# A change to a kernel

A Trainium2 kernel in Tile for eight cores. Each change is traced through the code before it is run; then its result is given, and at the end why.

## The inputs

From the reference program:

~~~python
kernel_name = 'mk_adaln_d1_jaxref_r4_8ba7d6'
~~~

The reference program's inputs, by name, type and shape, before any split over the cores:

~~~text
L0_attn_x: bfloat16 [1, 4096, 256]
L0_attn_Wq: bfloat16 [256, 256]
L0_attn_Wk: bfloat16 [256, 256]
L0_attn_Wv: bfloat16 [256, 256]
L0_attn_Wo: bfloat16 [256, 256]
L0_ffn_ln_scale: bfloat16 [256]
L0_ffn_ln_bias: bfloat16 [256]
L0_ffn_attn_w: bfloat16 [256, 256]
L0_ffn_attn_b: bfloat16 [256]
L0_ffn_gate_w: bfloat16 [8, 256]
L0_ffn_w1: bfloat16 [8, 256, 1024]
L0_ffn_b1: bfloat16 [8, 1024]
L0_ffn_w2: bfloat16 [8, 1024, 256]
L0_ffn_b2: bfloat16 [8, 256]
L0_ffn_next_w: bfloat16 [256, 256]
L0_ffn_next_b: bfloat16 [256]
L0_c: bfloat16 [1, 256]
L0_wmod: bfloat16 [256, 1536]
~~~

## The kernel

This version passes the check below.

~~~python
import numpy as np
import ml_dtypes
import concourse.bass as bass
from concourse import mybir
FP32 = mybir.dt.float32
BF16 = mybir.dt.bfloat16
ALU = mybir.AluOpType
ACT = mybir.ActivationFunctionType
ENG = mybir.EngineType
AX = mybir.AxisListType
SHIFT = 48.0
DEN_MAX, DEN_MIN = 1e35, 1e-31
SCALE = 0.25
S, D, H, HD = 4096, 256, 16, 16
def input_shard_spec():
    return {}
def _consts():
    bf = ml_dtypes.bfloat16
    inv = 1.0 / 10000.0 ** (np.arange(0, HD, 2, dtype=np.float64) / HD)
    ang = np.arange(S, dtype=np.float64)[:, None] * inv[None, :]
    cos = np.repeat(np.cos(ang), 2, axis=1).T
    sin = np.repeat(np.sin(ang), 2, axis=1).T
    ktab = np.tile(np.concatenate([cos, sin], 0), (4, 1)).astype(np.float32)
    qtab = np.zeros((8, 128, 2, 512), np.float32)
    for i in range(8):
        qtab[i, :, 0] = np.tile(cos[:, i::8], (8, 1))
        qtab[i, :, 1] = np.tile(sin[:, i::8], (8, 1))
    ident = np.eye(128, dtype=np.float32)
    pk = np.zeros((128, 256), np.float32)
    qa = np.zeros((128, 256), np.float32)
    qb = np.zeros((128, 256), np.float32)
    for g2 in range(2):
        for g in range(4):
            base = g2 * 64 + g * 16
            col = g2 * 128 + g * 32
            for d in range(16):
                pk[base + d, col + d] = 1
                pk[base + d, col + 16 + d] = 1
                qa[base + d, col + d] = 1
                qb[base + d, col + 16 + d] = 1
                if d % 2 == 0:
                    qb[base + d + 1, col + d] = -1
                    qa[base + d + 1, col + 16 + d] = 1
                else:
                    qb[base + d - 1, col + d] = 1
                    qa[base + d - 1, col + 16 + d] = -1
    perm = np.concatenate([pk, qa, qb, ident], 1).astype(bf)
    mA = np.zeros((8, 128, 128), np.float32)
    mI = np.zeros((128, 18), np.float32)
    p = np.arange(128)
    for h in range(2):
        mI[64 * h : 64 * h + 16, 0:16] = np.eye(16)
        mI[64 * h : 64 * h + 32, 16] = 1
        mI[64 * h + 32 : 64 * h + 64, 17] = 1
        for i in range(8):
            for jj in range(16):
                mA[i, 64 * h + jj] = np.where(p > 8 * jj + i, -1e30, 0.0)
    mB = np.zeros((8, 128, 1024), np.float32)
    for i in range(8):
        mB[i] = np.where(np.arange(1024)[None, :] > 8 * p[:, None] + i, -1e30, 0.0)
    ei = np.zeros((128, 2, 128), np.float32)
    for t2 in range(2):
        for e4 in range(4):
            ei[t2 * 4 + e4, t2, e4 * 32 : e4 * 32 + 32] = 1
    return ktab, qtab, perm, mA.astype(bf), mI.astype(bf), mB.astype(bf), ei.astype(bf), ident
def _pack(segs):
    units, cur, room = [], [], 512
    for kt, lo, hi in segs:
        while lo < hi:
            n = min(room, hi - lo)
            cur.append((kt, lo, lo + n))
            lo += n
            room -= n
            if room == 0:
                units.append(cur)
                cur, room = [], 512
    if cur:
        units.append(cur)
    return units
UNITS_A = _pack([(kt, 16 * kt, 512) for kt in range(32)])
UNITS_B = _pack(
    [(kt, 16 * kt, 256) for kt in range(16)]
    + [(kt, max(256, 16 * kt), 384) for kt in range(24)]
    + [(kt, max(384, 16 * kt), 512) for kt in range(32)]
)
def kernel(tc, ins, outs):
    nc = tc.nc
    out = outs[0]
    x = ins["L0_attn_x"][0]
    ktab, qtab, perm, mA, mI, mB, ei, identf = _consts()
    ktab_d = nc.inline_tensor(ktab, name="ktab_c")
    qtab_d = nc.inline_tensor(qtab, name="qtab_c")
    perm_d = nc.inline_tensor(perm, name="perm_c")
    mA_d = nc.inline_tensor(mA, name="mask_a_c")
    mI_d = nc.inline_tensor(mI, name="mask_i_c")
    mB_d = nc.inline_tensor(mB, name="mask_b_c")
    ei_d = nc.inline_tensor(ei, name="ei_c")
    idf_d = nc.inline_tensor(identf, name="identf_c")
    with (
        tc.sbuf_pool(name="const", bufs=1) as cp,
        tc.sbuf_pool(name="work", bufs=2) as wp,
        tc.sbuf_pool(name="pbuf", bufs=8) as pp,
        tc.psum_pool(name="ps_s", bufs=2) as ps_s,
        tc.psum_pool(name="ps_o", bufs=1) as ps_o,
        tc.psum_pool(name="ps_m", bufs=2) as ps_m,
        tc.manual_schedule(engines={ENG.PE, ENG.Activation, ENG.DVE}),
    ):
        early_cm = tc.sbuf_pool(name="early", bufs=1)
        ep = early_cm.__enter__()
        def psm(dt=FP32):
            return ps_m.tile([128, 512 if dt == FP32 else 1024], dt, name="m", tag="m")
        perm_t = cp.tile([128, 896], BF16, name="perm_t")
        nc.sync.dma_start(out=perm_t[:], in_=perm_d[:, :])
        pid = nc.sync.partition_id()
        ident = perm_t[:, 768:896]
        cT = cp.tile([128, 2], BF16, name="cT")
        wk_n = ep.tile([128, 2, 256], BF16, name="wk_n", tag="wkn")
        wq_n = ep.tile([128, 2, 256], BF16, name="wq_n", tag="wqn")
        wv_n = ep.tile([128, 2, 256], BF16, name="wv_n", tag="wvn")
        wmod = ep.tile([128, 2, 1536], BF16, name="wmod")
        x_own = cp.tile([128, 4, 256], BF16, name="x_own")
        qt_t = ep.tile([128, 2, 512], FP32, name="qt_t")
        mA_t = cp.tile([128, 128], BF16, name="mA_t")
        mI_t = cp.tile([128, 18], BF16, name="mI_t")
        ei_t = cp.tile([128, 2, 128], BF16, name="ei_t")
        idf = cp.tile([128, 128], FP32, name="idf")
        w1 = cp.tile([128, 8, 2, 1024], BF16, name="w1")
        b1p = cp.tile([128, 1024], BF16, name="b1p")
        b2p = cp.tile([128, 256], BF16, name="b2p")
        nbp = cp.tile([128, 256], BF16, name="nbp")
        one0 = cp.tile([128, 128], BF16, name="one0")
        lnsc = cp.tile([128, 2], BF16, name="lnsc")
        lnbi = cp.tile([128, 2], BF16, name="lnbi")
        attb = cp.tile([128, 2], BF16, name="attb")
        def ldw(t, name, eng):
            eng.dma_start(out=t[:], in_=ins[name].rearrange("(k p) d -> p k d", p=128))
        xk = ep.tile([128, 4, 256], BF16, name="xk")
        ctk = ep.tile([128, 512], FP32, name="ctk")
        wm = ins["L0_wmod"].rearrange("(k p) d -> p k d", p=128)
        nc.sync.dma_start(
            out=xk[:],
            in_=x.rearrange("(c t p) d -> c p t d", c=8, p=128)[bass.ds(pid, 1)].rearrange("c p t d -> p (c t) d"),
        )
        warm = ep.tile([128, 512], BF16, name="warm")
        nc.vector.memset(warm[:], 0.0)
        wexp = ep.tile([128, 1], FP32, name="wexp")
        nc.scalar.activation(out=wexp[:], in_=warm[:, 0:1], func=ACT.Exp)
        ldw(wk_n, "L0_attn_Wk", nc.scalar)
        nc.scalar.dma_start(out=cT[:], in_=ins["L0_c"][0, :].rearrange("(k p) -> p k", p=128))
        nc.sync.dma_start(out=wmod[:, :, 0:512], in_=wm[:, :, 0:512])
        nc.sync.dma_start(
            out=x_own[:],
            in_=x.rearrange("(t p i) d -> i p t d", i=8, p=128)[bass.ds(pid, 1)].rearrange("i p t d -> p (i t) d"),
        )
        ldw(wq_n, "L0_attn_Wq", nc.sync)
        nc.sync.dma_start(out=ctk[:], in_=ktab_d[:, bass.ds(pid * 512, 512)])
        ldw(wv_n, "L0_attn_Wv", nc.sync)
        nc.sync.dma_start(out=qt_t[:], in_=qtab_d[bass.ds(pid, 1)].rearrange("i p a n -> p (i a) n"))
        nc.sync.dma_start(out=mI_t[:], in_=mI_d[:, :])
        nc.sync.dma_start(out=mA_t[:], in_=mA_d[bass.ds(pid, 1)].rearrange("i p n -> p (i n)"))
        def late_loads():
            nc.sync.dma_start(out=wmod[:, :, 512:1536], in_=wm[:, :, 512:1536])
            nc.sync.dma_start(out=idf[:], in_=idf_d[:, :])
            nc.sync.dma_start(out=ei_t[:], in_=ei_d[:, :, :])
            nc.sync.dma_start(out=b1p[0:8, :], in_=ins["L0_ffn_b1"][:, :])
            nc.sync.dma_start(out=b2p[0:8, :], in_=ins["L0_ffn_b2"][:, :])
            nc.sync.dma_start(out=nbp[0:1, :], in_=ins["L0_ffn_next_b"].rearrange("(o d) -> o d", o=1))
            for t, n in ((lnsc, "L0_ffn_ln_scale"), (lnbi, "L0_ffn_ln_bias"), (attb, "L0_ffn_attn_b")):
                nc.sync.dma_start(out=t[:], in_=ins[n].rearrange("(k p) -> p k", p=128))
        def load_w1():
            for e in range(8):
                nc.vector.memset(w1[:, e, 0, 0:1], 0.0)
                nc.sync.dma_start(out=w1[:, e], in_=ins["L0_ffn_w1"][e].rearrange("(k p) h -> p k h", p=128))
        nhalf = cp.tile([128, 8], FP32, name="nhalf")
        nc.gpsimd.memset(nhalf[:], -0.5)
        onec = cp.tile([128, 1], BF16, name="onec")
        nc.gpsimd.memset(onec[:], 1.0)
        zer = cp.tile([128, 128], BF16, name="zer")
        nc.gpsimd.memset(zer[:], 0.0)
        ex = cp.tile([128, 2], FP32, name="ex")
        sc = cp.tile([128, 2], BF16, name="sc")
        par = cp.tile([128, 2], FP32, name="par")
        modc = cp.tile([128, 4], FP32, name="modc")
        def silu():
            nc.scalar.activation(out=ex[:], in_=cT[:], func=ACT.Exp, scale=-1.0)
            nc.vector.tensor_scalar(out=ex[:], in0=ex[:], scalar1=1.0, scalar2=None, op0=ALU.add)
            nc.vector.reciprocal(out=ex[:], in_=ex[:])
            nc.vector.tensor_mul(sc[:], cT[:], ex[:])
        def mod_cols():
            mps = ps_o.tile([128, 512], FP32, name="mps", tag="ot0")
            for m in range(4):
                for k in range(2):
                    nc.tensor.matmul(
                        mps[:, m : m + 1], lhsT=wmod[:, k, 128 * m : 128 * m + 128], rhs=sc[:, k : k + 1],
                        start=(k == 0), stop=(k == 1),
                    )
            nc.scalar.copy(out=modc[:, 0:2], in_=mps[:, 0:2])
            nc.scalar.activation(out=modc[:, 2:4], in_=mps[:, 2:4], func=ACT.Identity, bias=1.0)
        WK = ep.tile([128, 2, 512], BF16, name="WK")
        WQA = ep.tile([128, 2, 512], BF16, name="WQA")
        WQB = ep.tile([128, 2, 512], BF16, name="WQB")
        WV = ep.tile([128, 2, 256], BF16, name="WV")
        def wprep(dst, src, po, n, banks):
            for dk in range(2):
                for hf in range(2):
                    nc.tensor.matmul(
                        banks[dk][:, hf * n : hf * n + n], lhsT=src[:, hf, 128 * dk : 128 * dk + 128],
                        rhs=perm_t[:, po : po + n], start=True, stop=True,
                    )
            for dk in range(2):
                nc.scalar.copy(out=dst[:, dk, :], in_=banks[dk][:, 0 : 2 * n])
        def sbanks():
            sp = ps_s.tile([128, 2, 512], FP32, name="sp", tag="sp")
            return [sp[:, 0, :], sp[:, 1, :]]
        def rstd(mv, nt, name, pool):
            ve = pool.tile([128, nt], FP32, name="ve_" + name, tag=f"ve{nt}")
            rs = pool.tile([128, nt], FP32, name="rs_" + name, tag=f"rs{nt}")
            nc.vector.tensor_scalar(out=ve[:], in0=mv[:, :, 1], scalar1=1e-5, scalar2=None, op0=ALU.add)
            nc.gpsimd.tensor_tensor(out=rs[:], in0=ve[:], in1=nhalf[:, 0:nt], op=ALU.pow)
            return rs
        Z = {}
        def normed(src, name, key):
            st = wp.tile([128, 4, 6], FP32, name="st_" + name, tag="st4")
            mv = wp.tile([128, 4, 2], FP32, name="mv_" + name, tag="mv4")
            for t in range(2):
                nc.vector.bn_stats(out=st[:, t, :], in_=src[:, t, :])
            yield
            for t in range(2, 4):
                nc.vector.bn_stats(out=st[:, t, :], in_=src[:, t, :])
            for t in range(4):
                nc.vector.bn_aggr(out=mv[:, t, :], in_=st[:, t, :])
            rs = rstd(mv, 4, name, wp)
            yield
            z = ep.tile([128, 4, 256], BF16, name="z_" + name, tag="z4", bufs=3)
            Z[key] = z
            for t in range(4):
                nc.vector.tensor_scalar(
                    out=z[:, t, :], in0=src[:, t, :], scalar1=mv[:, t, 0:1], scalar2=rs[:, t : t + 1],
                    op0=ALU.subtract, op1=ALU.mult,
                )
                if t % 2:
                    yield
        def step(g):
            if g is not None:
                next(g, None)
        hTk = [ep.tile([128, 512], BF16, name=f"hTk{k}") for k in range(2)]
        hTo = [ep.tile([128, 512], BF16, name=f"hTo{k}") for k in range(2)]
        def transp(z, acc=False):
            if acc:
                ps = [ps_o.tile([128, 1024], BF16, name=f"zt{k}", tag=f"ot{k}") for k in range(2)]
            else:
                ps = [psm(BF16) for _ in range(2)]
            for t in range(4):
                for dk in range(2):
                    nc.tensor.transpose(
                        ps[dk][:, t * 128 : t * 128 + 128], z[:, t, 128 * dk : 128 * dk + 128], ident
                    )
            return ps
        def modulate(ps, dst):
            nc.scalar.activation(
                out=dst[0][:], in_=ps[0][:, 0:512], func=ACT.Identity, scale=modc[:, 2:3], bias=modc[:, 0:1]
            )
            nc.vector.tensor_scalar(
                out=dst[1][:], in0=ps[1][:, 0:512], scalar1=modc[:, 3:4], scalar2=modc[:, 1:2], op0=ALU.mult, op1=ALU.add
            )
        KG = [cp.tile([128, 8, 512], BF16, name=f"KG{G}") for G in range(4)]
        VG = [cp.tile([128, 8, 4, 8, 17], BF16, name=f"VG{h}") for h in range(2)]
        KS = [ep.tile([128, 512], BF16, name=f"KS{G}") for G in range(4)]
        VS = [ep.tile([128, 4, 8, 17], BF16, name=f"VS{h}") for h in range(2)]
        QT = [cp.tile([128, 2, 512], BF16, name=f"QT{G}", tag=f"QT{G}") for G in range(4)]
        def kproj(G):
            ps = psm()
            for dk in range(2):
                nc.tensor.matmul(
                    ps[:], lhsT=WK[:, dk, 128 * G : 128 * G + 128], rhs=hTk[dk][:], start=(dk == 0), stop=(dk == 1)
                )
            nc.vector.tensor_tensor(out=KS[G][:], in0=ps[:], in1=ctk[:], op=ALU.mult)
        def vproj(h, act=False):
            ps = psm()
            for t in range(4):
                for dk in range(2):
                    nc.tensor.matmul(
                        ps[:, t * 128 : t * 128 + 128], lhsT=hTk[dk][:, 128 * t : 128 * t + 128],
                        rhs=WV[:, dk, 128 * h : 128 * h + 128], start=(dk == 0), stop=(dk == 1),
                    )
            copy = nc.scalar.copy if act else nc.vector.tensor_copy
            copy(out=VS[h][:, :, :, 0:16], in_=ps[:].rearrange("p (t h d) -> p t h d", t=4, h=8))
        def share(g):
            moves = [(KG[G][:], KS[G][:]) for G in (2 * g, 2 * g + 1)]
            moves.append(
                (VG[g][:].rearrange("p c t h d -> p c (t h d)"), VS[g][:].rearrange("p t h d -> p (t h d)"))
            )
            with tc.collective(
                replica_groups=[list(range(8))], shared_outs=[m[0] for m in moves], sems=len(moves)
            ) as cc:
                incs = [
                    cc.remote_dma_broadcast_einops(dst, src, remote_sem=sem, repeat="R p f -> S p R f")
                    for sem, (dst, src) in zip(cc.sems, moves)
                ]
                for sem, inc, (dst, _) in zip(cc.sems, incs, moves):
                    cc.wait_inc(sem, inc, acquire=[dst])
        def qproj(G):
            ts = []
            for k, w in enumerate((WQA, WQB)):
                ps = psm()
                for dk in range(2):
                    nc.tensor.matmul(
                        ps[:], lhsT=w[:, dk, 128 * G : 128 * G + 128], rhs=hTo[dk][:], start=(dk == 0), stop=(dk == 1)
                    )
                tt = ep.tile([128, 512], FP32, name="tq", tag=f"tq{k}")
                nc.vector.tensor_tensor(out=tt[:], in0=ps[:], in1=qt_t[:, k, :], op=ALU.mult)
                ts.append(tt)
                yield
            tq = ep.tile([128, 512], BF16, name="tqs", tag="tqs")
            nc.vector.tensor_tensor(out=tq[:], in0=ts[0][:], in1=ts[1][:], op=ALU.add)
            for k in range(2):
                nc.vector.tensor_scalar(
                    out=QT[G][:, k, :], in0=tq[:], scalar1=par[:, k : k + 1], scalar2=None, op0=ALU.mult
                )
            yield
        for h in range(2):
            nc.gpsimd.memset(VS[h][:, :, :, 16:17], 1.0)
        nk, no = normed(xk, "xk", "k"), normed(x_own, "own", "own")
        def warm_up(n):
            ps = ps_s.tile([128, 2, 512], FP32, name="sp", tag="sp")
            for _ in range(n):
                nc.tensor.matmul(ps[:, 0, :], lhsT=warm[:, 0:128], rhs=warm[:], start=True, stop=True)
        warm_up(6)
        wprep(WK, wk_n, 0, 256, sbanks())
        warm_up(4)
        step(nk)
        step(nk)
        silu()
        step(nk)
        step(nk)
        mod_cols()
        wprep(WQA, wq_n, 256, 256, sbanks())
        warm_up(3)
        zk = transp(Z["k"])
        step(no)
        modulate(zk, hTk)
        step(no)
        wprep(WQB, wq_n, 512, 256, sbanks())
        kproj(0)
        step(no)
        step(no)
        kproj(1)
        warm_up(3)
        modulate(transp(Z["own"], acc=True), hTo)
        nc.vector.tensor_copy(out=par[:], in_=mI_t[:, 16:18])
        for _ in qproj(0):
            pass
        wprep(WV, wv_n, 768, 128, sbanks())
        vproj(0, act=True)
        q1 = qproj(1)
        next(q1)
        share(0)
        for t in (b1p, b2p, nbp, one0):
            nc.gpsimd.memset(t[:], 0.0)
        nc.gpsimd.memset(one0[0:1, :], 1.0)
        late_loads()
        GA = cp.tile([128, 256], FP32, name="GA")
        SB = cp.tile([128, 256], FP32, name="SB")
        CB1 = cp.tile([128, 256], FP32, name="CB1")
        GB = cp.tile([128, 256], FP32, name="GB")
        WOP = cp.tile([128, 2, 256], BF16, name="WOP")
        WA = cp.tile([128, 2, 256], BF16, name="WA")
        WN = cp.tile([128, 2, 256], BF16, name="WN")
        def bg_mod():
            scb = ep.tile([128, 2, 128], BF16, name="scb")
            nc.vector.tensor_copy(out=scb[:], in_=sc[:].unsqueeze(2).to_broadcast([128, 2, 128]))
            tmp = ep.tile([128, 2, 256], FP32, name="gtmp", tag="tq1")
            for i, (d0, d1) in enumerate(((GA, SB), (CB1, GB))):
                ps = psm()
                for k in range(2):
                    nc.tensor.matmul(
                        ps[:], lhsT=scb[:, k, :], rhs=wmod[:, k, 512 + 512 * i : 1024 + 512 * i],
                        start=(k == 0), stop=(k == 1),
                    )
                for j, d in enumerate((d0, d1)):
                    src = ps[:, 256 * j : 256 * j + 256]
                    if d is SB:
                        nc.vector.tensor_copy(out=d[:], in_=src)
                    elif d is CB1:
                        nc.vector.tensor_scalar(out=d[:], in0=src, scalar1=1.0, scalar2=None, op0=ALU.add)
                    else:
                        nc.vector.tensor_scalar(
                            out=tmp[:, 0, :], in0=src, scalar1=0.0, scalar2=2.0, op0=ALU.is_ge, op1=ALU.mult
                        )
                        nc.vector.tensor_scalar(
                            out=tmp[:, 1, :], in0=src, scalar1=-1.0, scalar2=None, op0=ALU.mult
                        )
                        nc.vector.tensor_tensor(out=tmp[:, 1, :], in0=tmp[:, 1, :], in1=src, op=ALU.max)
                        nc.vector.tensor_scalar(
                            out=tmp[:, 1, :], in0=tmp[:, 1, :], scalar1=0.25, scalar2=None, op0=ALU.max
                        )
                        nc.vector.scalar_tensor_tensor(
                            out=d[:], in0=tmp[:, 0, :], scalar=-1.0, in1=tmp[:, 1, :], op0=ALU.add, op1=ALU.mult
                        )
                yield
        def bg_wt(dst, src, gain):
            ps = psm(BF16)
            for k in range(2):
                for hf in range(2):
                    nc.tensor.transpose(
                        ps[:, k * 256 + hf * 128 : k * 256 + hf * 128 + 128], src[:, hf, 128 * k : 128 * k + 128], ident
                    )
            for k in range(2):
                if gain is None:
                    nc.vector.tensor_copy(out=dst[:, k, :], in_=ps[:, 256 * k : 256 * k + 256])
                else:
                    nc.vector.tensor_tensor(out=dst[:, k, :], in0=ps[:, 256 * k : 256 * k + 256], in1=gain[:], op=ALU.mult)
            yield
        attb32 = cp.tile([128, 2], FP32, name="attb32")
        lnsc32 = cp.tile([128, 2], FP32, name="lnsc32")
        avg = cp.tile([128, 128], BF16, name="avg")
        nc.gpsimd.memset(avg[:], 1.0 / 256)
        def bg_wa(src):
            nc.vector.tensor_copy(out=lnsc32[:], in_=lnsc[:])
            nc.vector.tensor_copy(out=attb32[:], in_=attb[:])
            ps = psm(BF16)
            for k in range(2):
                for hf in range(2):
                    nc.tensor.transpose(
                        ps[:, k * 256 + hf * 128 : k * 256 + hf * 128 + 128], src[:, hf, 128 * k : 128 * k + 128], ident
                    )
            wt = ep.tile([128, 2, 256], BF16, name="wa_t", tag="tqs")
            nc.vector.tensor_copy(out=wt[:].rearrange("p k n -> p (k n)"), in_=ps[:, 0:512])
            ws = ep.tile([128, 2, 256], BF16, name="wa_s", tag="tq0")
            for k in range(2):
                nc.vector.tensor_scalar(
                    out=ws[:, k, :], in0=wt[:, k, :], scalar1=lnsc32[:, k : k + 1], scalar2=None, op0=ALU.mult
                )
            yield
            pm = psm()
            for k in range(2):
                nc.tensor.matmul(pm[:, 0:256], lhsT=avg[:], rhs=ws[:, k, :], start=(k == 0), stop=(k == 1))
            for m in range(2):
                for k in range(2):
                    nc.tensor.matmul(
                        pm[:, 256 + m : 257 + m], lhsT=wt[:, k, 128 * m : 128 * m + 128], rhs=lnbi[:, k : k + 1],
                        start=(k == 0), stop=(k == 1),
                    )
            for k in range(2):
                nc.vector.tensor_tensor(out=WA[:, k, :], in0=ws[:, k, :], in1=pm[:, 0:256], op=ALU.subtract)
            nc.vector.tensor_tensor(out=attb32[:], in0=attb32[:], in1=pm[:, 256:258], op=ALU.add)
            yield
        def bg_all():
            kproj(2)
            yield
            kproj(3)
            yield
            vproj(1)
            share(1)
            load_w1()
            wo_n = ep.tile([128, 2, 256], BF16, name="wo_n", tag="wkn")
            wa_n = ep.tile([128, 2, 256], BF16, name="wa_n", tag="wqn")
            wn_n = ep.tile([128, 2, 256], BF16, name="wn_n", tag="wvn")
            ldw(wo_n, "L0_attn_Wo", nc.sync)
            ldw(wa_n, "L0_ffn_attn_w", nc.sync)
            ldw(wn_n, "L0_ffn_next_w", nc.sync)
            yield
            for G in (2, 3):
                yield from qproj(G)
            yield from bg_mod()
            yield from bg_wt(WOP, wo_n, GA)
            yield from bg_wa(wa_n)
            yield from bg_wt(WN, wn_n, None)
        def to_late():
            early_cm.__exit__(None, None, None)
            late_cm = tc.sbuf_pool(name="late", bufs=1, reuse_waits="tile")
            lp = late_cm.__enter__()
            late.append(late_cm)
            late.append(lp)
            w2 = lp.tile([128, 8, 8, 256], BF16, name="w2")
            late.append(w2)
            for e in range(8):
                nc.sync.dma_start(out=w2[:, e], in_=ins["L0_ffn_w2"][e].rearrange("(k p) d -> p k d", p=128))
            ready.append(1)
        late = []
        ready = []
        OD = [cp.tile([128, 512], FP32, name=f"OD{G}", tag=f"OD{G}") for G in range(4)]
        bgq = []
        clock = [0]
        HEAVY = 101
        def add_bg(g):
            bgq.append([clock[0] + 1, g, False])
        def bg(heavy=True):
            for ent in bgq:
                if ent[0] <= clock[0] and (heavy or not ent[2]):
                    try:
                        d = next(ent[1]) or 0
                        ent[2] = d >= 100
                        ent[0] = clock[0] + d % 100
                        return True
                    except StopIteration:
                        bgq.remove(ent)
                        return bg(heavy)
            return False
        def scores(unit, G, pr):
            sp = ps_s.tile([128, 2, 512], FP32, name="sp", tag="sp")
            off = 0
            offs = []
            for kt, lo, hi in unit:
                n = hi - lo
                c, kk = kt // 4, kt % 4
                diag = lo == 16 * kt
                for hh in range(2):
                    r = slice(64 * hh, 64 * hh + 64)
                    nc.tensor.matmul(
                        sp[:, hh, off : off + n], lhsT=KG[G][r, c, 128 * kk : 128 * kk + 128], rhs=QT[G][r, pr, lo:hi],
                        start=True, stop=not diag, skip_group_check=True,
                    )
                if diag:
                    for hh in range(2):
                        r = slice(64 * hh, 64 * hh + 64)
                        nc.tensor.matmul(
                            sp[:, hh, off : off + 16], lhsT=mA_t[r, :], rhs=mI_t[r, 0:16],
                            start=False, stop=True, skip_group_check=True,
                        )
                offs.append((kt, off, lo, hi))
                off += n
            pt = pp.tile([128, 2, 512], BF16, name="pt", tag="pt")
            nc.scalar.activation(out=pt[:, :, 0:off], in_=sp[:, :, 0:off], func=ACT.Exp, scale=SCALE, bias=-SHIFT)
            return (G, pr, offs, pt)
        def pv(ot, item):
            for n_i in range(len(item[0][2])):
                for G, pr, offs, pt in item:
                    kt, off, lo, hi = offs[n_i]
                    c, kk = kt // 4, kt % 4
                    for hh in range(2):
                        g = pr + 2 * hh
                        nc.tensor.matmul(
                            ot[G][32 * g : 32 * g + 17, lo:hi], lhsT=VG[G // 2][:, c, kk, 4 * (G % 2) + g, :],
                            rhs=pt[:, hh, off : off + hi - lo], start=False, stop=(kt == 31), skip_group_check=True,
                        )
        OT = {}
        pend = []
        def flush(hook):
            it = pend.pop(0)
            G = it[0][0]
            if G not in OT:
                OT[G] = ps_o.tile([128, 512], FP32, name=f"ot{G}", tag=f"ot{G % 2}")
                nc.tensor.matmul(
                    OT[G][:], lhsT=zer[:], rhs=QT[0][:, 0, :], start=True, stop=False, skip_group_check=True
                )
            pv(OT, it)
            for kt, off, lo, hi in it[0][2]:
                if kt % 8 == 7 and lo // 128 == kt // 8:
                    t = kt // 8
                    nc.vector.tensor_copy(out=OD[G][:, 128 * t : 128 * t + 128], in_=OT[G][:, 128 * t : 128 * t + 128])
                    hook(G, t)
        def run_pass(units, groups, rate, hook, acc=0.0):
            for unit in units:
                for G in groups:
                    clock[0] += 1
                    a = scores(unit, G, 0)
                    while len(pend) >= (2 if clock[0] > 6 else 3):
                        flush(hook)
                    for _ in q1:
                        pass
                    acc += rate
                    if acc >= 2:
                        bg(False)
                    b = scores(unit, G, 1)
                    if acc >= 1:
                        acc = min(acc, 2) - 1
                        bg()
                    pend.append([a, b])
        add_bg(bg_all())
        run_pass(UNITS_A, (0, 1), 0.55, lambda G, t: None, acc=-2.0)
        X2 = [cp.tile([128, 256], FP32, name=f"X2_{t}", tag=f"X2_{t}") for t in range(4)]
        XA = [[cp.tile([128, 128], BF16, name=f"XA_{t}_{k}") for k in range(2)] for t in range(4)]
        lim = cp.tile([128, 8], FP32, name="lim")
        def post(t, fast=False):
            pt = psm()
            for G in range(4):
                nc.tensor.transpose(pt[:, 128 * G : 128 * G + 128], OD[G][:, 128 * t : 128 * t + 128], idf[:])
            ov = pt[:].rearrange("p (h d) -> p h d", d=32)
            rec = wp.tile([128, 16], FP32, name="rec")
            nc.vector.tensor_scalar(
                out=rec[:], in0=ov[:, :, 16], scalar1=DEN_MIN, scalar2=DEN_MAX, op0=ALU.max, op1=ALU.min
            )
            nc.vector.reciprocal(out=rec[:], in_=rec[:])
            on = wp.tile([128, 16, 16], BF16, name="on")
            nc.vector.tensor_tensor(
                out=on[:], in0=ov[:, :, 0:16], in1=rec[:].unsqueeze(2).to_broadcast([128, 16, 16]), op=ALU.mult
            )
            nc.vector.tensor_reduce(out=lim[:, t : t + 1], in_=ov[:, :, 16], axis=AX.X, op=ALU.max)
            nc.vector.tensor_reduce(out=lim[:, 4 + t : 5 + t], in_=ov[:, :, 16], axis=AX.X, op=ALU.min)
            yield 2
            yield from post_rest(t, on, fast)
        def post_rest(t, on, fast):
            p2 = psm(BF16)
            onf = on[:].rearrange("p h d -> p (h d)")
            for k in range(2):
                nc.tensor.transpose(p2[:, 128 * k : 128 * k + 128], onf[:, 128 * k : 128 * k + 128], ident)
            onT = wp.tile([128, 256], BF16, name="onT")
            nc.vector.tensor_copy(out=onT[:], in_=p2[:, 0:256])
            yield 1
            p3 = psm()
            for k in range(2):
                nc.tensor.matmul(
                    p3[:, 0:256], lhsT=onT[:, 128 * k : 128 * k + 128], rhs=WOP[:, k, :], start=(k == 0), stop=(k == 1)
                )
            nc.vector.tensor_tensor(out=X2[t][:], in0=p3[:, 0:256], in1=x_own[:, t, :], op=ALU.add)
            st = wp.tile([128, 6], FP32, name="st1", tag="st1")
            mv = wp.tile([128, 1, 2], FP32, name="mv1", tag="mv1")
            nc.vector.bn_stats(out=st[:], in_=X2[t][:])
            nc.vector.bn_aggr(out=mv[:, 0, :], in_=st[:])
            rs = rstd(mv, 1, f"a{t}", wp)
            y = wp.tile([128, 256], FP32, name="y")
            nc.vector.scalar_tensor_tensor(
                out=y[:], in0=X2[t][:], scalar=mv[:, 0, 0:1], in1=CB1[:], op0=ALU.subtract, op1=ALU.mult
            )
            flb = wp.tile([128, 256], BF16, name="flb")
            nc.vector.scalar_tensor_tensor(
                out=flb[:], in0=y[:], scalar=rs[:, 0:1], in1=SB[:], op0=ALU.mult, op1=ALU.add
            )
            st2 = wp.tile([128, 6], FP32, name="st2", tag="st1")
            mv2 = wp.tile([128, 1, 2], FP32, name="mv2", tag="mv1")
            nc.vector.bn_stats(out=st2[:], in_=flb[:])
            nc.vector.bn_aggr(out=mv2[:, 0, :], in_=st2[:])
            rs2 = rstd(mv2, 1, f"b{t}", wp)
            yield 2
            p4 = psm(BF16)
            for k in range(2):
                nc.tensor.transpose(p4[:, 128 * k : 128 * k + 128], flb[:, 128 * k : 128 * k + 128], ident)
            flT = wp.tile([128, 256], BF16, name="flT")
            if fast:
                nc.scalar.copy(out=flT[:], in_=p4[:, 0:256])
            else:
                nc.vector.tensor_copy(out=flT[:], in_=p4[:, 0:256])
            yield 1
            p5 = psm()
            for k in range(2):
                nc.tensor.matmul(
                    p5[:, 0:256], lhsT=flT[:, 128 * k : 128 * k + 128], rhs=WA[:, k, :], start=(k == 0), stop=(k == 1)
                )
            xa = wp.tile([128, 256], BF16, name="xa")
            nc.vector.scalar_tensor_tensor(
                out=xa[:], in0=p5[:, 0:256], scalar=rs2[:, 0:1], in1=flb[:], op0=ALU.mult, op1=ALU.add
            )
            yield 1
            p6 = [psm(BF16) for _ in range(2)]
            for k in range(2):
                nc.tensor.transpose(p6[k][:, 0:128], xa[:, 128 * k : 128 * k + 128], ident)
            for m in range(2):
                if fast and m == 0:
                    nc.scalar.activation(
                        out=XA[t][m][:], in_=p6[m][:, 0:128], func=ACT.Identity,
                        bias=attb32[:, m : m + 1],
                    )
                else:
                    nc.vector.tensor_scalar(
                        out=XA[t][m][:], in0=p6[m][:, 0:128], scalar1=attb32[:, m : m + 1],
                        scalar2=None, op0=ALU.add,
                    )
            yield HEAVY
        posts = []
        HP = [None] * 4
        def ffn1_mm(t, mh, o_all, ms=range(4)):
            e0 = 4 * (t % 2)
            for mm in ms:
                m = mh * 4 + mm
                o = o_all[:, 128 * mm : 128 * mm + 128]
                nc.tensor.matmul(
                    o, lhsT=b1p[:, 128 * m : 128 * m + 128], rhs=ei_t[:, t % 2, :], start=True, stop=False,
                    skip_group_check=True,
                )
                for e in range(4):
                    for k in range(2):
                        nc.tensor.matmul(
                            o[:, 32 * e : 32 * e + 32], lhsT=w1[:, e0 + e, k, 128 * m : 128 * m + 128],
                            rhs=XA[t][k][:, 32 * e : 32 * e + 32], start=False, stop=(k == 1), skip_group_check=True,
                        )
        def pre_ffn(t):
            yield from post(t)
            while not ready:
                yield 1
            HP[t] = late[1].tile([128, 2, 512], FP32, name=f"HP{t}", tag=f"HP{t}")
            for mh in range(2):
                ps = psm()
                ffn1_mm(t, mh, ps, (0, 1))
                if (t, mh) == (2, 1):
                    nc.vector.tensor_copy(out=HP[t][:, mh, 0:256], in_=ps[:, 0:256])
                    return
                yield HEAVY
                ffn1_mm(t, mh, ps, (2, 3))
                nc.vector.tensor_copy(out=HP[t][:, mh, :], in_=ps[:])
                yield HEAVY
        def hook(G, t):
            if G == 3:
                g = pre_ffn(t) if t < 3 else post(t, fast=True)
                if t < 3:
                    add_bg(g)
                posts.append(g)
        while bgq:
            bg()
        to_late()
        run_pass(UNITS_B, (2, 3), 2.0, hook)
        while pend:
            flush(hook)
        late_cm, lp, w2 = late
        obA = lp.tile([128, 272], BF16, name="obA")
        ob = [obA[:, 0:256]] + [lp.tile([128, 256], BF16, name=f"ob{t}", tag=f"ob{t}")[:] for t in (1, 2, 3)]
        evA = lp.tile([128, 8, 272], BF16, name="evA")
        def ffn(t, lp=lp, w2=w2, ob=ob, act=False, spare=None, direct=False):
            hg = lp.tile([128, 8, 128], BF16, name="hg", tag="hg", bufs=3)
            e0 = 4 * (t % 2)
            hv = hg[:].rearrange("p m n -> p (m n)")
            def bank(dt=FP32, half=0):
                if spare is not None and dt == FP32:
                    return spare[:, 256 * half : 256 * half + 256]
                return ps_o.tile([128, 512 if dt == FP32 else 1024], dt, name="ox", tag=f"ot{t % 2}")
            if spare is not None:
                src = [HP[t][:, 0, :], HP[t][:, 1, 0:256], spare[:, 256:512]]
                ffn1_mm(t, 1, spare, (2, 3))
                yield
            elif HP[t] is not None:
                src = [HP[t][:, mh, :] for mh in range(2)]
            else:
                sp = ps_s.tile([128, 2, 512], FP32, name="sp", tag="sp")
                src = [sp[:, 0, :], psm()[:]]
                ffn1_mm(t, 0, src[0])
                yield
            for mh in range(2):
                nc.scalar.activation(
                    out=hv[:, 512 * mh : 512 * mh + (512 if len(src) == 2 or mh == 0 else 256)], in_=src[mh], func=ACT.Gelu
                )
                if len(src) == 3 and mh == 1:
                    nc.scalar.activation(out=hv[:, 768:1024], in_=src[2], func=ACT.Gelu)
                yield
                if HP[t] is None and mh == 0:
                    ffn1_mm(t, 1, src[1])
                    yield
            p6 = bank()
            copy = nc.scalar.copy if act else nc.vector.tensor_copy
            eoT = wp.tile([128, 256], BF16, name="eoT")
            for k in range(2 if direct else 0):
                nc.tensor.matmul(
                    p6[:, 128 * k : 128 * k + 128], lhsT=b2p[:, 128 * k : 128 * k + 128], rhs=ei_t[:, t % 2, :],
                    start=(k == 0), stop=False, skip_group_check=True,
                )
            if not direct:
                nc.tensor.matmul(
                    p6[:, 0:256], lhsT=ei_t[:, t % 2, :], rhs=b2p[:], start=True, stop=False, skip_group_check=True
                )
            yield
            for ms in (range(3), range(3, 5), range(5, 8)):
                for m in ms:
                    for e in range(4):
                        hge = hg[:, m, 32 * e : 32 * e + 32]
                        for k in range(2 if direct else 0):
                            nc.tensor.matmul(
                                p6[:, 128 * k + 32 * e : 128 * k + 32 * e + 32],
                                lhsT=w2[:, e0 + e, m, 128 * k : 128 * k + 128], rhs=hge,
                                start=False, stop=(m == 7), skip_group_check=True,
                            )
                        if not direct:
                            nc.tensor.matmul(
                                p6[32 * e : 32 * e + 32, 0:256], lhsT=hge, rhs=w2[:, e0 + e, m, :],
                                start=False, stop=(m == 7), skip_group_check=True,
                            )
                if ms[0] < 5:
                    yield
            if direct:
                copy(out=eoT[:], in_=p6[:, 0:256])
            else:
                eo = wp.tile([128, 256], BF16, name="eo")
                copy(out=eo[:], in_=p6[:, 0:256])
                yield
                p7 = bank(BF16)
                for k in range(2):
                    nc.tensor.transpose(p7[:, 128 * k : 128 * k + 128], eo[:, 128 * k : 128 * k + 128], ident)
                copy(out=eoT[:], in_=p7[:, 0:256])
            yield
            p8 = bank(half=1)
            nc.tensor.matmul(p8[:, 0:256], lhsT=one0[:], rhs=nbp[:], start=True, stop=False)
            for k in range(2):
                nc.tensor.matmul(
                    p8[:, 0:256], lhsT=eoT[:, 128 * k : 128 * k + 128], rhs=WN[:, k, :], start=False, stop=(k == 1)
                )
            ge = wp.tile([128, 256], FP32, name="ge")
            nc.scalar.activation(out=ge[:], in_=p8[:, 0:256], func=ACT.Gelu)
            yield
            nc.vector.tensor_tensor(out=ge[:], in0=ge[:], in1=GB[:], op=ALU.mult)
            yield
            nc.vector.tensor_tensor(out=ob[t], in0=ge[:], in1=X2[t][:], op=ALU.add)
            yield
        def gather(*moves, late=()):
            with tc.collective(
                replica_groups=[list(range(8))], shared_outs=[m[0] for m in moves], sems=len(moves)
            ) as cc:
                incs = [
                    cc.remote_dma_broadcast_einops(dst, src, remote_sem=sem, repeat="R p f -> S p R f")
                    for sem, (dst, src, _) in zip(cc.sems, moves)
                ]
                for sem, inc, (dst, _, _) in zip(cc.sems, incs, moves):
                    cc.wait_inc(sem, inc, acquire=[dst])
            for _, _, rows in moves:
                for t, e in rows:
                    (nc.scalar if t in late else nc.sync).dma_start(
                        out=out[0, 1024 * t : 1024 * t + 1024, :].rearrange("(p i) d -> p i d", i=8), in_=e
                    )
        def drain(n):
            while bgq and n:
                clock[0] += 4
                bg()
                n -= 1
        def unsafe_columns():
            u = wp.tile([128, 8], FP32, name="unsafe")
            nc.gpsimd.tensor_scalar(out=u[:, 0:4], in0=lim[:, 0:4], scalar1=DEN_MAX, scalar2=None, op0=ALU.is_gt)
            nc.gpsimd.tensor_scalar(out=u[:, 4:8], in0=lim[:, 4:8], scalar1=DEN_MIN, scalar2=None, op0=ALU.is_lt)
            nc.gpsimd.tensor_copy(out=obA[:, 256:264], in_=u[:])
            nc.gpsimd.tensor_copy(out=obA[:, 264:272], in_=u[:])
        def unsafe_sum():
            ub = wp.tile([128, 1], BF16, name="ub")
            ui = wp.tile([1, 1], mybir.dt.int32, name="ui")
            nc.vector.tensor_reduce(out=ub[:], in_=evA[:, :, 256:272], axis=AX.XY, op=ALU.max)
            pu = psm()
            nc.tensor.matmul(pu[0:1, 0:1], lhsT=ub[:], rhs=onec[:], start=True, stop=True)
            nc.vector.tensor_scalar(out=ui[:], in0=pu[0:1, 0:1], scalar1=1.0, scalar2=None, op0=ALU.min)
            return ui
        dm = ps_s.tile([128, 2, 512], FP32, name="sp", tag="sp")
        def keep_warm(n):
            for _ in range(n):
                nc.tensor.matmul(
                    dm[:, 0, :], lhsT=zer[:], rhs=QT[0][:, 0, :], start=True, stop=True, skip_group_check=True
                )
        p3 = posts[3]
        f0, f1 = [ffn(t, act=True) for t in range(2)]
        f2 = ffn(2, act=True, spare=dm[:, 1, :])
        f3 = ffn(3, act=True, direct=True)
        def go(*gens):
            for g in gens:
                next(g, None)
        keep_warm(1)
        go(p3)
        drain(100)
        go(f0, f0, f1, f1)
        go(f0, f2, f0)
        go(p3)
        go(f2, f0)
        go(p3)
        go(f0)
        unsafe_columns()
        go(f2)
        go(f1, f1, f1, f0, f1)
        go(f0)
        go(p3)
        go(f2, f1, f2)
        go(f0, f0)
        go(p3)
        go(f1, f2, f1)
        go(p3)
        go(f2)
        go(f3, f3)
        go(f1, f2)
        go(f3, f3, f3, f2, f2)
        go(f2, f3, f3, f3, f3, f3, f3)
        ev = [evA[:, :, 0:256]]
        ev += [lp.tile([128, 8, 256], BF16, name=f"ev{t}", tag=g)[:] for t, g in ((1, "ev1"), (2, "HP0"), (3, "HP1"))]
        gather(
            (evA[:], obA[:], [(0, ev[0])]), *((ev[t], ob[t], [(t, ev[t])]) for t in (1, 2, 3)), late=(2,)
        )
        ui = unsafe_sum()
        unsafe = nc.values_load(ui[0:1, 0:1], min_val=0, max_val=1)
        late_cm.__exit__(None, None, None)
        with tc.If(unsafe > 0), tc.sbuf_pool(name="exact", bufs=1) as xp:
            w2x = xp.tile([128, 8, 8, 256], BF16, name="w2x")
            for e in range(8):
                nc.sync.dma_start(out=w2x[:, e], in_=ins["L0_ffn_w2"][e].rearrange("(k p) d -> p k d", p=128))
            mB_t = xp.tile([128, 2, 512], BF16, name="mB_t")
            nc.sync.dma_start(
                out=mB_t[:], in_=mB_d[bass.ds(pid, 1)].rearrange("i p (a n) -> p (i a) n", a=2)
            )
            def exact_heads(t):
                onx = xp.tile([128, 16, 16], BF16, name="onx", tag="onx", bufs=2)
                for h in range(16):
                    G, g = divmod(h, 4)
                    r = slice(64 * (g // 2), 64 * (g // 2) + 64)
                    lq = QT[G][r, g % 2, 128 * t : 128 * t + 128]
                    mx = xp.tile([128, 4], FP32, name="mx", tag="mx", bufs=2)
                    nm = xp.tile([128, 1], FP32, name="nm", tag="nm", bufs=2)
                    def masked(j):
                        sp = ps_s.tile([128, 2, 512], FP32, name="sp", tag="sp")
                        for k in range(2):
                            nc.tensor.matmul(
                                sp[:, k, :], lhsT=lq, rhs=KG[G][r, 2 * j + k, :], start=True, stop=True,
                                skip_group_check=True,
                            )
                        if j < t:
                            return sp
                        sm = xp.tile([128, 2, 512], FP32, name="sm", tag="sm", bufs=2)
                        nc.vector.tensor_tensor(out=sm[:], in0=sp[:], in1=mB_t[:], op=ALU.add)
                        return sm
                    for j in range(t + 1):
                        nc.vector.tensor_reduce(out=mx[:, j : j + 1], in_=masked(j)[:], axis=AX.XY, op=ALU.max)
                    nc.vector.tensor_reduce(out=nm[:], in_=mx[:, 0 : t + 1], axis=AX.X, op=ALU.max)
                    nc.vector.tensor_scalar(out=nm[:], in0=nm[:], scalar1=-SCALE, scalar2=None, op0=ALU.mult)
                    po = ps_o.tile([128, 512], FP32, name="pox", tag=f"ot{h % 2}")
                    for j in range(t + 1):
                        pe = pp.tile([128, 2, 512], BF16, name="pt", tag="pt")
                        nc.scalar.activation(out=pe[:], in_=masked(j)[:], func=ACT.Exp, scale=SCALE, bias=nm[:, 0:1])
                        pf = pe[:].rearrange("p a n -> p (a n)")
                        pst_ = psm(BF16)
                        for m in range(8):
                            nc.tensor.transpose(
                                pst_[:, 128 * m : 128 * m + 128], pf[:, 128 * m : 128 * m + 128], ident
                            )
                        pT = pp.tile([128, 2, 512], BF16, name="pt", tag="pt")
                        nc.vector.tensor_copy(out=pT[:].rearrange("p a n -> p (a n)"), in_=pst_[:])
                        for m in range(8):
                            nc.tensor.matmul(
                                po[:, 0:17], lhsT=pT[:, m // 4, 128 * (m % 4) : 128 * (m % 4) + 128],
                                rhs=VG[h // 8][:, 2 * j + m // 4, m % 4, h % 8, :], start=(j == 0 and m == 0),
                                stop=(j == t and m == 7),
                            )
                    rx = xp.tile([128, 1], FP32, name="rx", tag="rx", bufs=2)
                    nc.vector.reciprocal(out=rx[:], in_=po[:, 16:17])
                    nc.vector.tensor_scalar(
                        out=onx[:, h, :], in0=po[:, 0:16], scalar1=rx[:, 0:1], scalar2=None, op0=ALU.mult
                    )
                return onx
            for t in range(4):
                HP[t] = None
                for _ in post_rest(t, exact_heads(t), False):
                    pass
                obx = xp.tile([128, 256], BF16, name="obx", tag="obx", bufs=2)
                evx = xp.tile([128, 8, 256], BF16, name="evx", tag="evx", bufs=2)
                for _ in ffn(t, lp=xp, w2=w2x, ob={t: obx[:]}):
                    pass
                gather((evx[:], obx[:], [(t, evx[:])]))
~~~

## The check

Each version is built for the chip and then run in the instruction-level simulator with its race detector on. The run must end, and the outputs must be finite and agree with the reference within bounds. A version can fail by a data race, a semaphore race, a deadlock, NaN or inf, wrong values, a read of memory that it has not written, or a refusal by the build. The simulator fills memory that was never written with NaN and refuses most reads of bytes that still belong to an earlier tile. Tile gives a tile its slot at its first write; tiles of one tag take their slots in the order in which the code first writes them, while other ready work may be reordered; a deadlock over slots is found when the kernel is built.

## Change 1, to the kernel above

~~~diff
--- before.py
+++ after.py
@@ -685,10 +685,10 @@
                 if (t, mh) == (2, 1):
                     nc.vector.tensor_copy(out=HP[t][:, mh, 0:256], in_=ps[:, 0:256])
                     return
-                yield HEAVY
+                yield HEAVY + (t < 2)
                 ffn1_mm(t, mh, ps, (2, 3))
                 nc.vector.tensor_copy(out=HP[t][:, mh, :], in_=ps[:])
-                yield HEAVY
+                yield HEAVY + (t < 2)
         def hook(G, t):
             if G == 3:
                 g = pre_ffn(t) if t < 3 else post(t, fast=True)
~~~

### Trace

1. The diff, in order.
 - Hunk line 1: the yield between the two halves of a `ps` bank in `pre_ffn` becomes 102 for t = 0, 1 (101 for t = 2).
 - Hunk line 2: the yield after the copy into `HP[t]` changes the same way.
 - No operand, shape or size changes. What moves is the trace-time order of background pieces, and with it the use of PSUM tag `m` (`ps_m`, `bufs=2`, one bank each).

2. Decoding of 102. `ent[2] = d >= 100` is still True and `ent[0] = clock[0] + d % 100` becomes clock + 2. The piece stays heavy, but it is eligible one clock later.

3. Calls per clock in pass B. With rate 2.0, trip 0 has acc 2: `bg(False)`, then acc = 1 and `bg()`. Later trips have acc 3 and the same two calls. Call them F (heavy skipped) and H (any), scanned in queue order.

4. Hook times. UNITS_B begins with lengths 256, 240, ..., and kt = 7 covers 1456..1600, so its lo = 112 piece is in unit 2. kt = 15 (lo = 240) covers 2160..2176, unit 4. The second segment has 2624 columns, so kt = 23 (lo = 368) covers 4784..4800, unit 9. G = 3 of unit u is trip 2u+1. `pend` holds two, so an item is flushed two trips later. Hooks fire at trips 7, 11 and 21, and `add_bg` makes the generators ready at 8, 12 and 22. Call them P0, P1, P2.

5. Pieces: S1 `pt`, yield 2; S2 `p2`, 1; S3 `p3`, 2; S4 `p4`, 1; S5 `p5`, 1; S6 two `p6`, HEAVY; S7 opens the mh = 0 bank; S8 closes it; S9 opens mh = 1; S10 closes it.

6. Common start. P0: S1 at 8, S2 10, S3 11, S4 13, S5 14, S6 15F, S7 16H. P1: S1 at 12, S2 14H, S3 15H, so ready at 17.

7. Passing version from there. 17F P1 S4, 17H P0 S8; 18F P1 S5, 18H P0 S9; 19F P1 S6, 19H P0 S10. Does S6 at 19 need a third bank while P0 holds one? `p6[0]` takes the free bank, and the read into `XA[t][0]` needs only `p6[0]`, so that bank can return for `p6[1]`. No cycle. Then 20H: P0 ends and P1 S7 runs; 21H P1 S8; 22F P2 S1; 22H P1 S9. At P2's S1 no ffn bank is open.

8. Changed version. 16H P0 S7, ready 18. 17F P1 S4; 17H nothing. 18F P1 S5, 18H P0 S8, ready 20. 19F P1 S6, heavy, ready 20. 20F nothing; 20H P0 S9 opens its mh = 1 bank, ready 22. 21F nothing; 21H P0 is not ready, so P1 S7 opens its mh = 0 bank, ready 23. Both slots of `m` are now open.

9. Trip 22. F skips P0 and P1 as heavy and takes P2 S1: `pt = psm()` followed by four `nc.tensor.transpose(pt[...], OD[G]..., idf[:])`. Only then does H run P0 S10, `ffn1_mm(t, mh, ps, (2, 3))` and its copy.

10. Can either bank be released before those transposes? P0's bank has its last writes and its read in S10 at 22H. P1's are in S8 at 23 or later. Both come later on TensorE. `tc.manual_schedule(engines={ENG.PE, ENG.Activation, ENG.DVE})` names PE, so its order is taken as written. The transpose waits for a slot; the slot waits for matmuls behind that transpose. The Trainium skill says matmuls start and complete in program order, so the queue will not carry S10 past the transpose. This is a cycle.

11. Could the scheduler move S10 ahead? S10's inputs, `XA[0]`, `w1`, `b1p` and `ei_t`, do not depend on P2, so a free reordering of PE and DVE would escape. The explicit manual schedule over PE is against it; the builder's handling is not printed.

12. Remaining places. After pass B, `drain(100)` adds 4 clocks per call, so a delay of 2 no longer withholds anything and P0..P2 would finish before `ffn` reads `HP`. `HP` columns, `XA` and `w1` keep their writers. Those places close, but they lie behind trip 22.

13. Forecast: the third tile of tag `m` at trip 22 meets two half-filled banks whose closing matmuls stand behind it on PE. The build should report a slot deadlock. The doubt is only in step 11.

Verdict before the run: it deadlocks (chance of passing: 9 in 100).

### Result

The version deadlocked.

~~~text
concourse.bass_interp.DeadlockException: Deadlock detected!
Tile m_3153 (needed by I-3154, InstMatmult from kernel.py::578) is waiting for a slot of tag 'm' (without tag= or offset=, a tile's tag is its name) of pool 'ps_m' (bufs=2); all of that tag's slots are held by m_3022, m_3101.
If the tiles on a line above must be live at the same time, raise bufs= for their tag or give some of them another tag.
Core 0, ins I-3155, InstMatmult from kernel.py::578 deadlocked waiting for instruction I-3154, InstMatmult from kernel.py::578 to start in instruction I-3155
Core 0, ins I-3156, InstMatmult from kernel.py::578 deadlocked waiting for instruction I-3154, InstMatmult from kernel.py::578 to start in instruction I-3156
Core 0, ins I-3159, InstTensorScalarPtr from kernel.py::581 deadlocked waiting for instruction I-3155, InstMatmult from kernel.py::578 to complete in instruction I-3159
Core 0, ins I-3159, InstTensorScalarPtr from kernel.py::581 deadlocked waiting for instruction I-3157, InstMatmult from kernel.py::578 to complete in instruction I-3159
Core 0, ins I-3159, InstTensorScalarPtr from kernel.py::581 deadlocked waiting for instruction 
~~~

## Trying a fix

Steps 8 to 10 found it. `m_3153`, needed by I-3154 at line 578, is the `pt` of step 9; `m_3022` and `m_3101`, holding both slots of `ps_m`, are its two half-filled banks. The first changed yield keeps them open; the second holds none.

~~~diff
--- before.py
+++ after.py
@@ -686,5 +686,5 @@
                     nc.vector.tensor_copy(out=HP[t][:, mh, 0:256], in_=ps[:, 0:256])
                     return
-                yield HEAVY + (t < 2)
+                yield HEAVY
                 ffn1_mm(t, mh, ps, (2, 3))
                 nc.vector.tensor_copy(out=HP[t][:, mh, :], in_=ps[:])
~~~

P0 now opens at 16H and 19H and closes at 17H and 20H. P1 opens at 21H and 24H and closes at 22H and 25H. P2's first piece at 22F and third at 25F each meet one open bank, leaving one slot. Its double `p6` at 29F meets none, and P2 ends at 32H, before trip 33. The added delay only moves finished-bank gaps; the remaining risk is a miscounted trip. Chance of passing: 93 in 100.

The patched version passed the check.

The run confirms that delaying only between finished banks passes; it was not run on a chip. It runs the second changed yield alone; the first alone was not run. By the same replay the first alone closes block 0's second bank at 21H, so `post(2)` at 22F would meet only block 1's open bank. The second yield holds no bank, but its delay moves block 0's second opening from 19H to 20H, so both delays together make the two open banks at 22F. The patch cures the fault. It gives up half of the change: blocks 0 and 1 no longer wait the extra clock between the halves of a bank. Raising `bufs` is no alternative, since `ps_s`, `ps_o` and `ps_m` already take all eight banks.

## Why change 1 failed

The deciding rule, from the code and the message, is that a slot is freed only after its tile's last access, and TensorE work here keeps written order. A bank held across a yield therefore stays held until its own closing piece is written.

In the kernel before the change the same yields were protected by timing: with 101, block 0 has ended and block 1's first bank is closed when `post(2)` starts at trip 22, so no bank is open there.

On a chip. The build stops while the instructions are being ordered, so no program exists and nothing reaches a chip.

The trace in hindsight. Steps 8 to 10 decided it. Recounting UNITS_B (1456, 2160, 4784), the hook trips 7, 11, 21 and every F and H call gives the same figures. Step 9 gives one reason loosely: block 1 is passed over at trip 22 because it is not due until 23, as well as being heavy. Step 11 rested on an unprinted point, whether S10, its matmuls and its copy, could be reordered past block 2's first piece; the reported deadlock settles it, since no way round was found. Step 12's remarks on `drain(100)` were not tested by the failing version, since its build stopped with the deadlock. In the patched version the replay has blocks 0 to 2 finished in pass B, so the pass tells nothing about them either.

To carry over. When a change alters yield delays of interleaved generators that hold a PSUM bank across a yield, replay the scheduler clock by clock and count the open tiles of that tag against `bufs` before each new first write.
